# A change to a kernel

A Trainium2 kernel in Tile. Each change is traced through the code before it is run; then its result is given, and at the end why.

## The inputs

From the reference program:

~~~python
kernel_name = 'mk_conv_preact_d1_conv_nchw256_8b64b0'
def setup_inputs(seed: int = 0):
    np.random.seed(seed)
    _w = jnp.asarray
    def _rec_inputs():
        import jax
        import jax.numpy as jnp
        _gk = jax.random.key(seed)
        x = 7.22e-05 + 1 * jax.random.normal(jax.random.fold_in(_gk, 1), (32, 256, 32, 32), jnp.float32)
        return x
    x = _rec_inputs()
    def _L0_conv_setup():
        import jax, jax.numpy as jnp
        import numpy as np
        N_HEADS = 8
        EMBED_C = 256
        OUT_C = 256
        MASK_CENTER = True
        def _to_multihead(t):
            B, C, S = t.shape
            return jnp.transpose(t.reshape(B, N_HEADS, C // N_HEADS, S), (0, 1, 3, 2))
        key = jax.random.key(seed)
        ks = jax.random.split(key, 5)
        B, C, H, W = (32, 256, 32, 32)
        x = jax.random.normal(ks[0], (B, C, H, W), dtype=jnp.float32)
        s = 1.0 / np.sqrt(C)
        q_w = jax.random.normal(ks[1], (EMBED_C, C), dtype=jnp.float32) * s
        q_b = jax.random.normal(ks[2], (EMBED_C,), dtype=jnp.float32) * s
        kv_w = jax.random.normal(ks[3], (EMBED_C + OUT_C, C), dtype=jnp.float32) * s
        kv_b = jax.random.normal(ks[4], (EMBED_C + OUT_C,), dtype=jnp.float32) * s
        return {'x': x, 'q_w': q_w, 'q_b': q_b, 'kv_w': kv_w, 'kv_b': kv_b}
    _L0_conv_all = _L0_conv_setup()
    _L0_conv_in = {k: v for k, v in _L0_conv_all.items() if k in ('q_w', 'q_b', 'kv_w', 'kv_b', )}
    del _L0_conv_all
    return {
        "x": x,
        "L0_conv_q_w": _L0_conv_in["q_w"],
        "L0_conv_q_b": _L0_conv_in["q_b"],
        "L0_conv_kv_w": _L0_conv_in["kv_w"],
        "L0_conv_kv_b": _L0_conv_in["kv_b"],
    }
~~~

## The kernel

This version passes the check below.

~~~python
import math
from contextlib import ExitStack
import concourse.bass as bass
import concourse.tile as tile
from concourse import mybir
from concourse.masks import make_identity
from concourse._compat import with_exitstack
F32 = mybir.dt.float32
I32 = mybir.dt.int32
AF = mybir.ActivationFunctionType
ALU = mybir.AluOpType
AX = mybir.AxisListType
ENG = mybir.EngineType
PSUM = bass.MemoryType.PSUM
P = 128
HD = 32
CPG = 8
HALF = 512
MASKED = -10000.0
LOWEST = -1.0e30
SUM_MIN = 1.0e-20
SUM_MAX = 1.0e20
HALFBANK = HALF // 2
ROW = 64
@with_exitstack
def tile_norm_attention_residual(
    ctx: ExitStack,
    tc: tile.TileContext,
    x: bass.AP,
    q_w: bass.AP,
    q_b: bass.AP,
    kv_w: bass.AP,
    kv_b: bass.AP,
    out: bass.AP,
):
    nc = tc.nc
    B, C, H, W = x.shape
    S = H * W
    NG = C // P
    NB = S // P
    NH = S // HALF
    BPH = HALF // P
    SCALE = 1.0 / math.sqrt(HD)
    const = ctx.enter_context(tc.tile_pool(name="const", bufs=1))
    x_in = x.rearrange("b (g p) h w -> b p g (h w)", p=P)
    x_out = out.rearrange("b (g p) h w -> b p g (h w)", p=P)
    ident = const.tile([P, P], F32, name="ident")
    make_identity(nc, ident)
    ones = const.tile([P, 1], F32, name="ones")
    nc.gpsimd.memset(ones, 1.0)
    power = const.tile([P, NG], F32, name="power")
    nc.gpsimd.memset(power, -0.5)
    pick = const.tile([P, HD], F32, name="pick")
    nc.gpsimd.memset(pick, 1.0)
    avg = const.tile([P, P // CPG, CPG], F32, name="avg")
    nc.gpsimd.memset(avg, 1.0 / CPG)
    nc.gpsimd.affine_select(
        out=avg, in_=avg, pattern=[[-CPG, P // CPG], [0, CPG]],
        compare_op=ALU.is_ge, fill=0.0, base=0, channel_multiplier=1,
    )
    nc.gpsimd.affine_select(
        out=avg, in_=avg, pattern=[[CPG, P // CPG], [0, CPG]],
        compare_op=ALU.is_ge, fill=0.0, base=CPG - 1, channel_multiplier=-1,
    )
    avg = avg.rearrange("p a b -> p (a b)")
    in_range = const.tile([P, ROW], F32, name="in_range")
    nc.gpsimd.memset(in_range, 1.0)
    inv_last = const.tile([P, 4, HALF // HD], F32, name="inv_last")
    eps = const.tile([P, 1], F32, name="eps")
    nc.gpsimd.memset(eps, 1e-5)
    minus = const.tile([P, 1], F32, name="minus")
    nc.gpsimd.memset(minus, -1.0)
    pick_half = const.tile([P, HD // 4, 4], F32, name="pick_half")
    nc.gpsimd.memset(pick_half, 1.0)
    nc.gpsimd.affine_select(
        out=pick_half, in_=pick_half, pattern=[[0, HD // 4], [-HD, 4]],
        compare_op=ALU.is_ge, fill=0.0, base=0, channel_multiplier=1,
    )
    nc.gpsimd.affine_select(
        out=pick_half, in_=pick_half, pattern=[[0, HD // 4], [HD, 4]],
        compare_op=ALU.is_ge, fill=0.0, base=HD - 1, channel_multiplier=-1,
    )
    pick_half = pick_half.rearrange("p a b -> p (a b)")
    wT = const.tile([P, NG, 3 * C], F32, name="wT")
    qk_bias = const.tile([P, 2, NG], F32, name="qk_bias")
    v_bias_col = const.tile([P, NG], F32, name="v_bias_col")
    def unshifted():
        live = {}
        bank_free = tc.alloc_semaphore("bank_free")
        xpool = tc.alloc_tile_pool(name="xpool", bufs=4)
        def load(b):
            live["x", b] = xpool.tile([P, NG, S], F32, tag="x", name=f"x_{b}")
            for g in range(NG):
                nc.sync.dma_start(out=live["x", b][:, g, :], in_=x_in[b, :, g, :])
        load(0)
        work = tc.alloc_tile_pool(name="work", bufs=2)
        qkpool = tc.alloc_tile_pool(name="qkpool", bufs=3)
        epool = tc.alloc_tile_pool(name="epool", bufs=3)
        small = tc.alloc_tile_pool(name="small", bufs=2)
        dram = tc.alloc_tile_pool(name="dram", bufs=2, space=bass.MemoryType.DRAM)
        ps_s = tc.alloc_tile_pool(name="ps_s", bufs=3, space=PSUM)
        ps_o = tc.alloc_tile_pool(name="ps_o", bufs=1, space=PSUM)
        ps_m = tc.alloc_tile_pool(name="ps_m", bufs=1, space=PSUM)
        pools = [xpool, work, qkpool, epool, small, dram, ps_s, ps_o, ps_m]
        def misc(name):
            return ps_m.tile([P, HALF], F32, tag="misc", name=name)
        def load_weights():
            for n, w in enumerate((q_w, kv_w[0:C], kv_w[C : 2 * C])):
                live["wn", n] = epool.tile([P, 4, HALFBANK], F32, tag="eh", bufs=4, name=f"wn_{n}")[:, :NG, :C]
                nc.sync.dma_start(out=live["wn", n], in_=w.rearrange("(o p) c -> p o c", p=P))
            nc.sync.dma_start(out=qk_bias[:, 0, :], in_=q_b.rearrange("(g p) -> p g", p=P))
            nc.sync.dma_start(out=qk_bias[:, 1, :], in_=kv_b[0:C].rearrange("(g p) -> p g", p=P))
            nc.sync.dma_start(out=v_bias_col, in_=kv_b[C : 2 * C].rearrange("(g p) -> p g", p=P))
        def turn_weights(n):
            wn = live["wn", n]
            pt = ps_s.tile([P, 2, HALF], F32, tag="sT", name=f"wt_{n}")
            for cc in range(NG):
                for o in range(NG):
                    nc.tensor.transpose(pt[:, cc, o * P : (o + 1) * P], wn[:, o, cc * P : (cc + 1) * P], ident)
            nc.scalar.copy(wT[:, :, n * C : (n + 1) * C], pt[:, :, :C])
        def keep_busy(n):
            pt = ps_s.tile([P, 2, HALF], F32, tag="sT", name="busy")
            for _ in range(n):
                nc.tensor.matmul(pt[:, 0, :P], lhsT=ident, rhs=ident, start=True, stop=True)
        def spare(name):
            live["turn"] = live.get("turn", -1) + 1
            if live["turn"] in (1, 3, 5):
                return ps_o.tile([P, HALF], F32, tag="acc", name=name)
            return misc(name)
        def product(out, lhsT, rhs, start=True, stop=True):
            for c in range(P // HD):
                part = slice(HD * c, HD * (c + 1))
                nc.tensor.matmul(
                    out[part], lhsT=lhsT[:, part], rhs=rhs, start=start, stop=stop, skip_group_check=True
                )
        def norm_channels(b, g):
            if g == 0:
                live["mv", b] = small.tile([P, NG, 2], F32, tag="mv", name=f"mv_{b}")
            st = small.tile([P, NH, 6], F32, tag="st", name=f"st_{b}_{g}")
            for c in range(NH):
                nc.vector.bn_stats(st[:, c, :], live["x", b][:, g, c * HALF : (c + 1) * HALF])
            nc.vector.bn_aggr(live["mv", b][:, g, :], st)
        def norm_mean(b):
            mv = live["mv", b]
            pm = misc(f"pm_{b}")
            product(pm[:, :NG], avg, mv[:, :, 0])
            mean = small.tile([P, NG], F32, tag="mean", name=f"mean_{b}")
            nc.scalar.activation(mean, pm[:, :NG], AF.Identity, scale=-1.0)
            live["minus_mean", b], live["pm"] = mean, pm
        def norm_deviation(b):
            mv, minus_mean = live["mv", b], live["minus_mean", b]
            dev = small.tile([P, NG], F32, tag="dev", name=f"dev_{b}")
            if b == 0:
                nc.vector.tensor_sub(dev, mv[:, :, 0], live["pm"][:, :NG])
            else:
                nc.vector.tensor_add(dev, mv[:, :, 0], minus_mean)
            nc.vector.tensor_mul(dev, dev, dev)
            nc.vector.tensor_add(dev, dev, mv[:, :, 1])
            live["dev", b] = dev
        def norm_variance(b):
            pv = misc(f"pv_{b}")
            product(pv[:, :NG], avg, live.pop(("dev", b)))
            rstd = small.tile([P, NG], F32, tag="rstd", name=f"rstd_{b}")
            live["rstd", b] = rstd
            if b == 0:
                nc.vector.tensor_scalar_add(rstd, pv[:, :NG], 1e-5)
                return
            nc.scalar.activation(rstd, pv[:, :NG], AF.Identity, bias=eps)
        def norm_rstd(b):
            rstd = live["rstd", b]
            if b == 0:
                nc.gpsimd.tensor_tensor(rstd, rstd, power, ALU.pow)
                return
            nc.gpsimd.tensor_tensor(rstd, rstd, power, ALU.pow)
            live["shift", b] = small.tile([P, NG], F32, tag="shift", name=f"shift_{b}")
            nc.gpsimd.tensor_tensor(live["shift", b], live["minus_mean", b], rstd, ALU.mult)
        def norm_apply(b, hf, g):
            if (hf, g) == (0, 0):
                live["xn", b] = work.tile([P, NG, S], F32, tag="xn", name=f"xn_{b}")
            cols = slice(hf * HALF, (hf + 1) * HALF)
            xn, xt = live["xn", b][:, g, cols], live["x", b][:, g, cols]
            rstd = live["rstd", b][:, g : g + 1]
            if (b, hf, g) == (0, 0, 1):
                nc.scalar.activation(xn, live["less_mean"], AF.Identity, scale=rstd)
            elif b == 0:
                nc.vector.tensor_scalar(xn, xt, live["minus_mean", b][:, g : g + 1], rstd, ALU.add, ALU.mult)
            else:
                nc.scalar.activation(xn, xt, AF.Identity, bias=live["shift", b][:, g : g + 1], scale=rstd)
        def project_qk(b, g, n, hf):
            key = ("qk"[n], b, g)
            if hf == 0:
                live[key] = qkpool.tile([P, S], F32, tag="qk"[n], name=f"{'qk'[n]}_{b}_{g}")
            cols = slice(hf * HALF, (hf + 1) * HALF)
            pp = spare(f"pp_{b}_{g}_{n}_{hf}")
            for cc in range(NG):
                product(
                    pp, wT[:, cc, n * C + g * P : n * C + (g + 1) * P], live["xn", b][:, cc, cols],
                    start=cc == 0, stop=cc == NG - 1,
                )
            nc.scalar.activation(
                live[key][:, cols], pp, AF.Identity, bias=qk_bias[:, n, g : g + 1], scale=(SCALE, 1.0)[n],
            )
        def project_v(b, n):
            if n == 0:
                live["v", b] = work.tile([P, NB, C], F32, tag="v", name=f"v_{b}")
            pp = spare(f"ppv_{b}_{n}").rearrange("p (s c) -> p s c", c=C)
            for s in range(2):
                for cc in range(NG):
                    product(
                        pp[:, s, :], live["xn", b][:, cc, (2 * n + s) * P : (2 * n + s + 1) * P],
                        wT[:, cc, 2 * C : 3 * C], start=cc == 0, stop=cc == NG - 1,
                    )
            nc.scalar.copy(live["v", b][:, 2 * n : 2 * n + 2, :], pp)
        def projections(b):
            qk = [[lambda g=g, hf=hf, n=n: project_qk(b, g, n, hf) for n in range(2)] for g in range(NG) for hf in range(NH)]
            v = [lambda n=n: project_v(b, n) for n in range(NB // 2)]
            return qk[0] + v[:1] + qk[1][:1] + v[1:2] + qk[1][1:] + qk[2] + v[2:] + qk[3]
        def piece(g, hf, k, part=None):
            d = k - hf * BPH
            if d == 1:
                blocks = [(k, slice(P, HALF), slice(P, HALF)), (k + 2, slice(0, P), slice(3 * P, HALF))]
            elif d == 2:
                blocks = [(k, slice(0, HALFBANK), slice(HALFBANK, HALF))]
            elif part is not None:
                blocks = [(k, slice(0, HALFBANK), slice(part * HALFBANK, (part + 1) * HALFBANK))]
            else:
                blocks = [(k, slice(0, HALF), slice(0, HALF))]
            return g, hf, k, part, tuple(blocks)
        def scores_of(pc, pair, j, n=0):
            b, (g, hf, k, part, blocks) = pc
            rows = slice(HD * j, HD * (j + 1))
            kb, cols, of = blocks[n]
            return nc.tensor.matmul(
                pair[:, cols], lhsT=live["k", b, g][rows, kb * P : (kb + 1) * P],
                rhs=live["q", b, g][rows, hf * HALF + of.start : hf * HALF + of.stop],
                start=True, stop=True, skip_group_check=True,
            )
        def mask(pc, e, heads=slice(0, 4)):
            g, hf, k, part, blocks = pc
            if k < hf * BPH:
                return
            n = len(blocks)
            diagonal = e[:, heads, : n * P].rearrange("p j (n q) -> p j n q", q=P)
            nc.gpsimd.affine_select(
                out=diagonal, in_=diagonal, pattern=[[0, heads.stop - heads.start], [0, n], [1, P]],
                compare_op=ALU.is_gt, fill=0.0, base=0, channel_multiplier=-1,
            )
            if k == 0:
                nc.gpsimd.memset(e[0:1, heads, 0:1], 1.0)
        def scores(b, full, half):
            tag = "e0" if full[2] == 0 else "e"
            name = f"{b}_{full[0]}_{full[1]}_{full[2]}"
            e = epool.tile([P, 4, HALF], F32, tag=tag, bufs=4 if tag == "e0" else 3, name=f"{tag}_{name}")
            eh = epool.tile([P, 4, HALFBANK], F32, tag="eh", bufs=4, name=f"eh_{name}")
            pairs = [ps_s.tile([P, 2, HALF], F32, tag="sT", name=f"sT_{name}_{a}") for a in range(3)]
            short = pairs[2].rearrange("p bank (n q) -> p bank n q", n=2)
            last = b == B - 1 and full[:2] == (NG - 1, NH - 1) and half[2] == NB - 2
            short_of = lambda heads, n: [scores_of((b, half), short[:, j % 2, n, :], j) for j in heads]
            long_of = lambda heads, n: [scores_of((b, full), pairs[j // 2][:, j % 2, :], j, n) for j in heads]
            if not last:
                first = short_of((2, 3), 1)
                for n in range(len(full[4])):
                    long_of(range(4), n)
            else:
                long_of(range(4), 0)
                long_of((0, 1), 1)
                first = short_of((2, 3), 1)
                long_of((2, 3), 1)
            for ins in first:
                ins.then_inc(bank_free, 1)
                tc.no_tile_sem_insts.add(ins.ins.name)
            live["free"] = live.get("free", 0) + len(first)
            wait = nc.tensor.wait_ge(bank_free, live["free"])
            for ins in first:
                tc.declare_no_dep(wait.ins, ins.ins, reason="the semaphore orders them")
            for j in range(2):
                lo = scores_of((b, half), short[:, j, 0, :], j)
                for ins in first:
                    tc.declare_no_dep(lo.ins, ins.ins, reason="the semaphore orders them")
            for a in range(3):
                if a == 2:
                    exp = nc.scalar.activation(eh.rearrange("p (n bank) q -> p bank n q", n=2), short, AF.Exp)
                else:
                    nc.scalar.activation(e[:, 2 * a : 2 * a + 2, :], pairs[a], AF.Exp)
            for ins in first:
                tc.add_to_no_dep_group(f"first_{name}", ins.ins)
                tc.add_to_no_dep_group("first", ins.ins)
            tc.declare_no_dep(exp.ins, group=f"first_{name}", reason="through the last two products")
            tc.declare_fence(exp.ins, group=f"first_{name}")
            for heads in (range(2), range(2, 4)) if last else (range(4),):
                mask(full, e, slice(heads.start, heads.stop))
            mask(half, eh)
            live["e", b, full], live["e", b, half] = e, eh
        def values(b, pc, summed=True):
            g, hf, k, part, blocks = pc
            first, last = k == 0, k == hf * BPH + (1 if hf == 0 else 2)
            e = live.pop(("e", b, pc))
            if not summed:
                live["e", pc] = e
            if first:
                live["acc"] = ps_o.tile([P, HALF], F32, tag="acc", name=f"acc_{b}_{g}_{hf}")
                live["sum", b, g, hf] = e
            acc = live["acc"]
            for kb, cols, of in blocks:
                for j in range(4):
                    h = 4 * g + j
                    nc.tensor.matmul(
                        acc[HD * j : HD * (j + 1), of], lhsT=live["v", b][:, kb, h * HD : (h + 1) * HD],
                        rhs=e[:, j, cols], start=first, stop=last, skip_group_check=True,
                    )
                if not summed:
                    continue
                if not first:
                    total = live["sum", b, g, hf]
                    nc.vector.tensor_add(total[:, :, of], total[:, :, of], e[:, :, cols])
            if last and (b, g, hf) == (B - 1, NG - 1, NH - 1):
                live["num", b, NH * g + hf] = acc
            elif last:
                num = work.tile([P, HALF], F32, tag="num", bufs=8, name=f"num_{b}_{g}_{hf}")
                nc.scalar.copy(num, acc)
                live["num", b, NH * g + hf] = num
        def fold(b, n, rows):
            total = live["sum", b, *divmod(n, NH)]
            if (n, rows) == (1, HD):
                nc.gpsimd.drain()
            nc.gpsimd.dma_start(out=total[:rows], in_=total[rows : 2 * rows], accum_op=ALU.add)
        def stack(b, n):
            if n == 0:
                live["folded", b] = work.tile([P, 4, HALF], F32, tag="folded", bufs=1, name=f"folded_{b}")
            total = live.pop(("sum", b, *divmod(n, NH)))
            nc.sync.dma_start(out=live["folded", b][n * HD : (n + 1) * HD], in_=total[:HD])
        def sum_folded(b, heads):
            if heads.start == 0:
                live["rows", b] = small.tile([P, ROW], F32, tag="rows", name=f"rows_{b}")
            for j in heads:
                turned = small.tile([P, HALF], F32, tag="turned", bufs=1, name=f"turned_{b}_{j}")
                nc.vector.transpose(turned, live["folded", b][:, j, :])
                nc.vector.tensor_reduce(
                    live["rows", b][:, j * HALF // HD : (j + 1) * HALF // HD],
                    turned.rearrange("p (k r) -> p k r", r=HD), AX.X, ALU.add,
                )
        def sum_keys(pd, e, cols, of, start=True, stop=True, pick=pick):
            for j in range(4):
                nc.tensor.matmul(
                    pd[HD * j : HD * (j + 1), of], lhsT=pick, rhs=e[:, j, cols],
                    start=start, stop=stop, skip_group_check=True,
                )
        def sums(n, pcs, more=True):
            start = ("pd", n) not in live
            if start:
                live["pd", n] = misc(f"pd_{n}")
            for k, e in enumerate(pcs):
                if e is None:
                    e, blocks = live.pop(("sum", B - 1, *divmod(n, NH))), ((None, slice(0, HALF), slice(0, HALF)),)
                else:
                    e, blocks = live.pop(("e", e)) if ("e", e) in live else live["e", B - 1, e], e[4]
                for kb, cols, of in blocks:
                    sum_keys(live["pd", n], e, cols, of, start and k == 0, k == len(pcs) - 1 and not more)
            if n == 3:
                live["den", n] = live["pd", n]
            elif not more:
                live["den", n] = small.tile([P, HALF], F32, tag="den", bufs=2, name=f"den_{n}")
                nc.scalar.copy(live["den", n], live["pd", n])
        def check(rows, least, most):
            ok = in_range[:, : rows.shape[1]]
            nc.vector.scalar_tensor_tensor(ok, rows, least, ok, ALU.is_ge, ALU.mult)
            nc.vector.scalar_tensor_tensor(ok, rows, most, ok, ALU.is_le, ALU.mult)
        def check_inverses(inv):
            check(inv, 1.0 / SUM_MAX, 1.0 / SUM_MIN)
        def invert(b):
            rows = live["rows", b]
            check(rows, SUM_MIN, SUM_MAX)
            inv = small.tile([P, ROW], F32, tag="inv", name=f"inv_{b}")
            nc.vector.reciprocal(inv, rows)
            turned = small.tile([P, ROW], F32, tag="inv_turned", bufs=1, name=f"inv_turned_{b}")
            nc.vector.transpose(turned, inv)
            spread = dram.tile([2, 4, 2, HALF], F32, tag="inv", name=f"inverses_{b}")
            nc.sync.dma_start(
                out=spread.rearrange("a n j (m c) -> (n j m) a c", c=HD), in_=turned.rearrange("p (a c) -> p a c", a=2),
            )
            live["rb", b] = work.tile([P, 4, HALF], F32, tag="rb", bufs=1, name=f"rb_{b}")
            for h in range(4):
                nc.sync.dma_start(
                    out=live["rb", b][h * HD : (h + 1) * HD],
                    in_=spread[h // 2, :, h % 2, :].unsqueeze(0).broadcast_to([HD, 4, HALF]),
                )
        def invert_late(b):
            pd = misc(f"pd_{b}")
            every = slice(0, HALF)
            sum_keys(pd, live["folded", b], every, every, pick=pick_half)
            turned = small.tile([P, HALF], F32, tag="turned", bufs=1, name=f"turned_{b}")
            nc.vector.transpose(turned, pd)
            inv = small.tile([P, HALF // HD, 4], F32, tag="inv", name=f"inv_{b}")
            nc.vector.reciprocal(inv, turned.rearrange("p (k r) -> p k r", r=HD)[:, :, :4])
            back = small.tile([P, HALF], F32, tag="den", bufs=2, name=f"back_{b}")
            nc.vector.transpose(
                back.rearrange("p (k a n) -> p k a n", a=HD // 4, n=4),
                inv.unsqueeze(2).broadcast_to([P, HALF // HD, HD // 4, 4]),
            )
            live["rb", b] = work.tile([P, 4, HALF], F32, tag="rb", bufs=1, name=f"rb_{b}")
            for m in range(4):
                nc.sync.dma_start(out=live["rb", b][m::4], in_=back)
            check_inverses(inv.rearrange("p k n -> p (k n)"))
        def invert_here(b, n, within=slice(0, HALF)):
            if ("rb", b) not in live:
                live["rb", b] = work.tile([P, 4, HALF], F32, tag="folded", bufs=1, name="rb_last")
            k = (within.stop - within.start) // HD
            turned = small.tile([P, HALF], F32, tag="turned", bufs=1, name=f"turned_{b}_{n}_{within.start}")[:, : k * HD]
            nc.vector.transpose(turned, live["den", n][:, within])
            inv = inv_last[:, n, within.start // HD : within.stop // HD]
            nc.vector.reciprocal(inv, turned.rearrange("p (k r) -> p k r", r=HD)[:, :, 0])
            nc.vector.transpose(
                live["rb", b][:, n, within].rearrange("p (k r) -> p k r", r=HD),
                inv.unsqueeze(2).broadcast_to([P, k, HD]),
            )
        def finish(b, n, within=slice(0, HALF)):
            g, hf = divmod(n, NH)
            cols = slice(hf * HALF + within.start, hf * HALF + within.stop)
            num, rb, xt = live["num", b, n], live["rb", b][:, n, within], live["x", b]
            nc.vector.tensor_mul(rb, num[:, within], rb)
            nc.vector.scalar_tensor_tensor(rb, rb, v_bias_col[:, g : g + 1], xt[:, g, cols], ALU.add, ALU.add)
            if cols.start == 0:
                nc.vector.tensor_copy(rb[:, 0:1], xt[:, g, 0:1])
            nc.sync.dma_start(out=x_out[b, :, g, cols], in_=rb)
        def end_last(b):
            both = [slice(c * HALFBANK, (c + 1) * HALFBANK) for c in range(2)]
            for part in both:
                invert_here(b, 3, part)
            finish(b, 3, both[0])
            check_inverses(inv_last[:, 3])
            worst = const.tile([P, 1], F32, name="worst")
            nc.vector.tensor_reduce(worst, in_range, AX.X, ALU.min)
            pc = ps_s.tile([P, 2, HALF], F32, tag="sT", name="pc")[0:1, 0, 0:1]
            nc.tensor.matmul(pc, lhsT=ones, rhs=ones, start=True, stop=False)
            nc.tensor.matmul(pc, lhsT=worst, rhs=minus, start=False, stop=True)
            outside = const.tile([1, 1], I32, name="outside")
            nc.scalar.copy(outside, pc)
            finish(b, 3, both[1])
            return outside
        visits, products = [], []
        for g in range(NG):
            f = [[piece(g, 0, k) for k in range(3)], [piece(g, 1, k) for k in range(7)]]
            h = {(k, n): piece(g, 1, k, n) for k in (1, 2) for n in range(2)}
            visits += [
                (f[0][0], f[0][2]), (f[0][1], h[1, 0]), (f[1][0], h[1, 1]),
                (f[1][3], h[2, 0]), (f[1][4], h[2, 1]), (f[1][5], f[1][6]),
            ]
            products += [
                (f[0][0], f[0][2]), (f[0][1],), (f[1][0], h[1, 0], h[1, 1]),
                (f[1][3], h[2, 0]), (f[1][4], h[2, 1]), (f[1][5], f[1][6]),
            ]
        by_pe = [pc for n in (9, 10, 11) for pc in products[n]]
        N = len(visits)
        at, after = {}, {}
        def when(i, f, where=at):
            where.setdefault(i, []).append(f)
        def prepare(b, whens):
            for n, f in zip(whens, [
                lambda: norm_channels(b, 0), lambda: norm_channels(b, 1), lambda: norm_mean(b),
                lambda: norm_deviation(b), lambda: norm_variance(b), lambda: norm_rstd(b),
            ] + [lambda hf=hf, g=g: norm_apply(b, hf, g) for hf in range(NH) for g in range(NG)]):
                if n is None:
                    f()
                else:
                    when(n, f, after)
        PROJECT = (-5, -4, -3, -2, -1, 0, 1, 2, 3, 4, 5, 6)
        PREPARE = (-16, -15, -9, -9, -8, -8, -7, -6, -5, -3)
        SUMS = (3, 7, 9, 13)
        FINISH = (N + 13, N + 13, N + 14, N + 15)
        every = range(4)
        with tc.manual_schedule(engines={ENG.PE, ENG.Activation, ENG.DVE, ENG.Pool}):
            load_weights()
            if B > 1:
                load(1)
            junk = small.tile([P, 1], F32, tag="most", name="junk")
            nc.scalar.activation(junk, ones, AF.Exp)
            keep_busy(16)
            for g in range(NG):
                norm_channels(0, g)
            norm_mean(0)
            live["less_mean"] = work.tile([P, 4, HALF], F32, tag="folded", bufs=1, name="less_mean")[:, 0, :]
            nc.scalar.activation(
                live["less_mean"], live["x", 0][:, 1, :HALF], AF.Identity, bias=live["minus_mean", 0][:, 1:2]
            )
            turn_weights(0)
            norm_deviation(0)
            norm_variance(0)
            norm_rstd(0)
            for hf in range(NH):
                for g in range(NG):
                    norm_apply(0, hf, g)
                if hf == 0:
                    for n in (1, 2):
                        turn_weights(n)
                    keep_busy(3)
                    nc.vector.tensor_scalar_mul(qk_bias[:, 0, :], qk_bias[:, 0, :], SCALE)
            units = projections(0)
            for n, f in zip((None, None, None, 0, 0, 0) + PROJECT[6:], units):
                if n is None:
                    f()
                else:
                    when(n, f)
            if B > 1:
                prepare(1, (None, None, 0, 1, 2, 2, 3, 4, 5, 7))
            for b in range(B):
                first, last = b * N, b == B - 1
                if b >= 1:
                    for n, f in zip(PROJECT if not last else PROJECT[:-1] + (8,), projections(b)):
                        when(first + n, f)
                if b >= 2:
                    when(max(first - 2 * N + 6, 0), lambda b=b: load(b))
                    prepare(b, [first + n for n in PREPARE])
                if not last:
                    for n in every:
                        v = first + SUMS[n]
                        when(v, lambda b=b, n=n: fold(b, n, 2 * HD), after)
                        when(v + 2, lambda b=b, n=n: fold(b, n, HD), after)
                        when(v + 4, lambda b=b, n=n: stack(b, n))
                    late = b == B - 2
                    v = first + N
                    if late:
                        when(v + 5, lambda b=b: invert_late(b), after)
                    else:
                        when(v + 6, lambda b=b: sum_folded(b, every[:2]), after)
                        when(v + 7, lambda b=b: sum_folded(b, every[2:]), after)
                        when(v + 8, lambda b=b: invert(b))
                    for n in every:
                        v = first + (N + 8 + n // 2 if late else FINISH[n])
                        when(v, lambda b=b, n=n: finish(b, n), after)
                else:
                    when(first + 3, lambda: sums(0, [None], False), after)
                    when(first + 8, lambda: sums(1, [None], False), after)
                    when(first + 10, lambda: sums(2, [None], False), after)
                    when(first + 6, lambda b=b: invert_here(b, 0), after)
                    when(first + 7, lambda b=b: finish(b, 0), after)
                    when(first + 9, lambda b=b: invert_here(b, 1), after)
                    when(first + 10, lambda b=b: finish(b, 1), after)
                    when(first + 11, lambda b=b: invert_here(b, 2), after)
                    when(first + 11, lambda b=b: finish(b, 2), after)
                    when(first + 11, lambda: check_inverses(inv_last[:, :3].rearrange("p n k -> p (n k)")), after)
            for i in range(B * N + 1):
                if i < B * N:
                    scores(i // N, *visits[i % N])
                for f in at.pop(i, ()):
                    f()
                pcs = products[(i - 1) % N] if i else ()
                if i == B * N:
                    sums(3, pcs, False)
                if i == B * N - 1:
                    sums(3, [None, *products[9]])
                for pc in pcs:
                    values((i - 1) // N, pc, i <= (B - 1) * N or pc not in by_pe)
                if i == B * N - 1:
                    sums(3, pcs)
                for f in after.pop(i, ()):
                    f()
            assert not at and not after
            outside = end_last(B - 1)
        for p in reversed(pools):
            p.release()
        for ins in nc.cur_bb.bb.instructions:
            if "TilePoolBoundary op=release" in ins.concise():
                tc.declare_no_dep(ins, group="first", reason="exponentials behind them are waited for")
        return outside
    def shifted():
        with ExitStack() as inner:
            pool = inner.enter_context(tc.tile_pool(name="g_pool", bufs=1))
            z = pool.tile([P, NG, S], F32, name="z")
            nc.gpsimd.memset(z, 1e29)
            nc.sync.dma_start(out=x_out[0], in_=z)
    outside = unshifted()
    again = nc.values_load(outside[0:1, 0:1], min_val=0, max_val=P)
    with tc.If(again > 0):
        shifted()
_INS = ["x", "L0_conv_q_w", "L0_conv_q_b", "L0_conv_kv_w", "L0_conv_kv_b"]
def kernel(**inputs):
    import numpy as _np
    import concourse.bacc as _bacc
    import concourse.tile as _tile
    from concourse import mybir as _mybir
    from concourse.bass_utils import run_bass_kernel_spmd as _run
    nc = _bacc.Bacc("TRN2", target_bir_lowering=False, num_devices=1)
    arrays, args = {}, []
    for name in _INS:
        a = _np.ascontiguousarray(inputs[name])
        arrays[f"in_{name}_dram"] = a
        args.append(nc.dram_tensor(f"in_{name}_dram", a.shape, _mybir.dt.from_np(a.dtype), kind="ExternalInput").ap())
    shape = inputs["x"].shape
    args.append(nc.dram_tensor("out_0_dram", shape, _mybir.dt.float32, kind="ExternalOutput").ap())
    with _tile.TileContext(nc) as tc:
        tile_norm_attention_residual(tc, *args)
    r = _run(nc, [arrays], core_ids=[0])
    return r.results[0]["out_0_dram"]
~~~

## The check

Each version is built for the chip and then run in the instruction-level simulator with its race detector on. The run must end, and the outputs must be finite and agree with the reference within bounds. A version can fail by a data race, a semaphore race, a deadlock, NaN or inf, wrong values, a read of memory that it has not written, or a refusal by the build. The simulator fills memory that was never written with NaN and refuses most reads of bytes that still belong to an earlier tile. Tile gives a tile its slot at its first write; tiles of one tag take their slots in the order in which the code first writes them, while other ready work may be reordered; a deadlock over slots is found when the kernel is built. The race detector takes semaphore waits and drains, with what follows from them, as order. Queue order serves between TensorE's matmuls and transposes, except in the row-tile case below; on another engine it does not order a compute instruction's write after an earlier compute instruction's read, whatever the distance. It also counts as data races, when nothing orders them, two engines on one PSUM bank and 32-partition quadrant, reads included; two matmuls from different row tiles of one tiling mode into one bank and quadrant; and two Pool instructions in which different Q7 cores both read or both write the same 16 partitions, the cores being counted from each operand's start partition. A wait on an engine's compute instruction covers its earlier compute instructions. Most reads of SBUF or PSUM bytes last written under another tensor's name are refused, padding included.

## Change 1, to the kernel above

~~~diff
--- before.py
+++ after.py
@@ -68,8 +68,6 @@
     inv_last = const.tile([P, 4, HALF // HD], F32, name="inv_last")
     eps = const.tile([P, 1], F32, name="eps")
     nc.gpsimd.memset(eps, 1e-5)
-    minus = const.tile([P, 1], F32, name="minus")
-    nc.gpsimd.memset(minus, -1.0)
     pick_half = const.tile([P, HD // 4, 4], F32, name="pick_half")
     nc.gpsimd.memset(pick_half, 1.0)
     nc.gpsimd.affine_select(
@@ -427,15 +425,14 @@
             for part in both:
                 invert_here(b, 3, part)
             finish(b, 3, both[0])
-            check_inverses(inv_last[:, 3])
+            check_inverses(inv_last.rearrange("p n k -> p (n k)"))
             worst = const.tile([P, 1], F32, name="worst")
             nc.vector.tensor_reduce(worst, in_range, AX.X, ALU.min)
             pc = ps_s.tile([P, 2, HALF], F32, tag="sT", name="pc")[0:1, 0, 0:1]
-            nc.tensor.matmul(pc, lhsT=ones, rhs=ones, start=True, stop=False)
-            nc.tensor.matmul(pc, lhsT=worst, rhs=minus, start=False, stop=True)
+            nc.tensor.matmul(pc, lhsT=worst, rhs=ones, start=True, stop=True)
+            finish(b, 3, both[1])
             outside = const.tile([1, 1], I32, name="outside")
-            nc.scalar.copy(outside, pc)
-            finish(b, 3, both[1])
+            nc.vector.tensor_scalar(outside, pc, -1.0, float(P), ALU.mult, ALU.add)
             return outside
         visits, products = [], []
         for g in range(NG):
@@ -449,7 +446,7 @@
                 (f[0][0], f[0][2]), (f[0][1],), (f[1][0], h[1, 0], h[1, 1]),
                 (f[1][3], h[2, 0]), (f[1][4], h[2, 1]), (f[1][5], f[1][6]),
             ]
-        by_pe = [pc for n in (9, 10, 11) for pc in products[n]]
+        by_pe = [pc for n, m in ((9, 1), (10, 2), (11, 2)) for pc in products[n][:m]]
         N = len(visits)
         at, after = {}, {}
         def when(i, f, where=at):
@@ -511,33 +508,32 @@
                     when(max(first - 2 * N + 6, 0), lambda b=b: load(b))
                     prepare(b, [first + n for n in PREPARE])
                 if not last:
+                    late = b == B - 2
                     for n in every:
                         v = first + SUMS[n]
                         when(v, lambda b=b, n=n: fold(b, n, 2 * HD), after)
                         when(v + 2, lambda b=b, n=n: fold(b, n, HD), after)
-                        when(v + 4, lambda b=b, n=n: stack(b, n))
-                    late = b == B - 2
+                        when(v + (3 if late else 4), lambda b=b, n=n: stack(b, n))
                     v = first + N
                     if late:
-                        when(v + 5, lambda b=b: invert_late(b), after)
+                        when(v + 4, lambda b=b: invert_late(b), after)
                     else:
                         when(v + 6, lambda b=b: sum_folded(b, every[:2]), after)
                         when(v + 7, lambda b=b: sum_folded(b, every[2:]), after)
                         when(v + 8, lambda b=b: invert(b))
                     for n in every:
-                        v = first + (N + 8 + n // 2 if late else FINISH[n])
+                        v = first + (N + 7 + n // 2 if late else FINISH[n] - (b == B - 3))
                         when(v, lambda b=b, n=n: finish(b, n), after)
                 else:
                     when(first + 3, lambda: sums(0, [None], False), after)
                     when(first + 8, lambda: sums(1, [None], False), after)
                     when(first + 10, lambda: sums(2, [None], False), after)
-                    when(first + 6, lambda b=b: invert_here(b, 0), after)
-                    when(first + 7, lambda b=b: finish(b, 0), after)
+                    when(first + 5, lambda b=b: invert_here(b, 0), after)
+                    when(first + 6, lambda b=b: finish(b, 0), after)
                     when(first + 9, lambda b=b: invert_here(b, 1), after)
                     when(first + 10, lambda b=b: finish(b, 1), after)
                     when(first + 11, lambda b=b: invert_here(b, 2), after)
                     when(first + 11, lambda b=b: finish(b, 2), after)
-                    when(first + 11, lambda: check_inverses(inv_last[:, :3].rearrange("p n k -> p (n k)")), after)
             for i in range(B * N + 1):
                 if i < B * N:
                     scores(i // N, *visits[i % N])
@@ -547,11 +543,12 @@
                 if i == B * N:
                     sums(3, pcs, False)
                 if i == B * N - 1:
-                    sums(3, [None, *products[9]])
-                for pc in pcs:
+                    sums(3, products[9][:1])
+                late = {B * N - 1: pcs[:1], B * N: [products[10][1], *pcs]}
+                for pc in late.get(i, pcs):
                     values((i - 1) // N, pc, i <= (B - 1) * N or pc not in by_pe)
                 if i == B * N - 1:
-                    sums(3, pcs)
+                    sums(3, [*pcs, None])
                 for f in after.pop(i, ()):
                     f()
             assert not at and not after
@@ -565,9 +562,129 @@
     def shifted():
         with ExitStack() as inner:
             pool = inner.enter_context(tc.tile_pool(name="g_pool", bufs=1))
-            z = pool.tile([P, NG, S], F32, name="z")
-            nc.gpsimd.memset(z, 1e29)
-            nc.sync.dma_start(out=x_out[0], in_=z)
+            ps = inner.enter_context(tc.tile_pool(name="g_ps", bufs=1, space=PSUM))
+            v_bias = pool.tile([P, C], F32, name="v_bias")
+            nc.gpsimd.dma_start(out=v_bias, in_=kv_b[C : 2 * C].rearrange("(o c) -> o c", o=1).broadcast_to([P, C]))
+            masked_bias = pool.tile([P, 1], F32, name="masked_bias")
+            nc.gpsimd.memset(masked_bias, MASKED)
+            hidden_i = pool.tile([P, NB], I32, name="hidden_i")
+            nc.gpsimd.iota(hidden_i, pattern=[[-P, NB]], base=S, channel_multiplier=-1)
+            hidden = pool.tile([P, NB], F32, name="hidden")
+            nc.gpsimd.tensor_copy(hidden, hidden_i)
+            mask = pool.tile([P, 2 * S], F32, name="mask")
+            nc.gpsimd.memset(mask, 0.0)
+            nc.gpsimd.affine_select(
+                out=mask, in_=mask, pattern=[[-1, 2 * S]],
+                compare_op=ALU.is_gt, fill=LOWEST, base=S, channel_multiplier=1,
+            )
+            head_rows = pool.tile([P, 4], F32, name="head_rows")
+            nc.gpsimd.memset(head_rows, 1.0)
+            nc.gpsimd.affine_select(
+                out=head_rows, in_=head_rows, pattern=[[-HD, 4]],
+                compare_op=ALU.is_ge, fill=0.0, base=0, channel_multiplier=1,
+            )
+            nc.gpsimd.affine_select(
+                out=head_rows, in_=head_rows, pattern=[[HD, 4]],
+                compare_op=ALU.is_ge, fill=0.0, base=HD - 1, channel_multiplier=-1,
+            )
+            head_cols = pool.tile([P, 4 * P], F32, name="head_cols")
+            nc.gpsimd.memset(head_cols, 0.0)
+            for j in range(4):
+                nc.gpsimd.memset(head_cols[:, j * (P + HD) : j * (P + HD) + HD], 1.0)
+            with tc.For_i(0, B, 1) as b:
+                xt = pool.tile([P, NG, S], F32, name="g_x")
+                nc.gpsimd.dma_start(out=xt, in_=x_in[bass.ds(b, 1)].rearrange("o p g s -> p (o g) s"))
+                mv = pool.tile([P, NG, 2], F32, name="g_mv")
+                for g in range(NG):
+                    st = pool.tile([P, NH, 6], F32, name="g_st")
+                    for c in range(NH):
+                        nc.vector.bn_stats(st[:, c, :], xt[:, g, c * HALF : (c + 1) * HALF])
+                    nc.vector.bn_aggr(mv[:, g, :], st)
+                pp = ps.tile([P, HALF], F32, name="g_pp")
+                nc.tensor.matmul(pp[:, :NG], lhsT=avg, rhs=mv[:, :, 0], start=True, stop=True)
+                mean = pool.tile([P, NG], F32, name="g_mean")
+                nc.scalar.activation(mean, pp[:, :NG], AF.Identity, scale=-1.0)
+                dev = pool.tile([P, NG], F32, name="g_dev")
+                nc.gpsimd.tensor_tensor(dev, mv[:, :, 0], mean, ALU.add)
+                nc.gpsimd.tensor_tensor(dev, dev, dev, ALU.mult)
+                nc.gpsimd.tensor_tensor(dev, dev, mv[:, :, 1], ALU.add)
+                nc.tensor.matmul(pp[:, :NG], lhsT=avg, rhs=dev, start=True, stop=True)
+                rstd = pool.tile([P, NG], F32, name="g_rstd")
+                nc.scalar.activation(rstd, pp[:, :NG], AF.Identity, bias=eps)
+                nc.gpsimd.tensor_tensor(rstd, rstd, power, ALU.pow)
+                xn = pool.tile([P, NG, S], F32, name="g_xn")
+                for g in range(NG):
+                    nc.vector.tensor_scalar(
+                        xn[:, g, :], xt[:, g, :], mean[:, g : g + 1], rstd[:, g : g + 1], ALU.add, ALU.mult
+                    )
+                v = pool.tile([P, NB * C], F32, name="g_v")
+                still = pool.tile([P, NG, P], F32, name="g_still")
+                for k in range(NB):
+                    for cc in range(NG):
+                        nc.tensor.matmul(
+                            pp[:, :C], lhsT=xn[:, cc, k * P : (k + 1) * P], rhs=wT[:, cc, 2 * C : 3 * C],
+                            start=cc == 0, stop=cc == NG - 1,
+                        )
+                    nc.vector.tensor_add(v[:, k * C : (k + 1) * C], pp[:, :C], v_bias)
+                y = pool.tile([P, NG * S], F32, name="g_y")
+                nc.gpsimd.tensor_copy(y, xt.rearrange("p g s -> p (g s)"))
+                with tc.For_i(0, NG, 1) as g:
+                    qk = pool.tile([P, 2 * S], F32, name="g_qk")
+                    for n in range(2):
+                        nc.gpsimd.tensor_copy(still, wT[:, :, bass.ds(n * C + g * P, P)])
+                        for hf in range(NH):
+                            for cc in range(NG):
+                                nc.tensor.matmul(
+                                    pp, lhsT=still[:, cc, :], rhs=xn[:, cc, hf * HALF : (hf + 1) * HALF],
+                                    start=cc == 0, stop=cc == NG - 1,
+                                )
+                            nc.scalar.activation(
+                                qk[:, n * S + hf * HALF : n * S + (hf + 1) * HALF], pp, AF.Identity,
+                                bias=qk_bias[:, n, bass.ds(g, 1)], scale=(SCALE, 1.0)[n],
+                            )
+                    vg = pool.tile([P, NB, P], F32, name="g_vg")
+                    nc.gpsimd.tensor_copy(vg, v.rearrange("p (k c) -> p k c", c=C)[:, :, bass.ds(g * P, P)])
+                    with tc.For_i(0, NB, 1) as i, tc.For_i(0, 4, 1) as j:
+                        qj = pool.tile([P, P], F32, name="g_qj")
+                        nc.scalar.activation(qj, qk[:, bass.ds(i * P, P)], AF.Identity, scale=head_rows[:, bass.ds(j, 1)])
+                        sc = ps.tile([P, S], F32, name="g_sc")
+                        for hf in range(NH):
+                            nc.tensor.matmul(
+                                sc[:, hf * HALF : (hf + 1) * HALF], lhsT=qj,
+                                rhs=qk[:, S + hf * HALF : S + (hf + 1) * HALF], start=True, stop=True,
+                            )
+                        e = pool.tile([P, S], F32, name="g_e")
+                        nc.vector.tensor_add(e, sc, mask[:, bass.ds(S - i * P, S)])
+                        shift = pool.tile([P, 1], F32, name="g_shift")
+                        nc.vector.tensor_reduce(shift, e, AX.X, ALU.max)
+                        nc.vector.tensor_scalar(shift, shift, -1.0, -MASKED, ALU.mult, ALU.min)
+                        rest = pool.tile([P, 1], F32, name="g_rest")
+                        nc.scalar.activation(rest, shift, AF.Exp, bias=masked_bias)
+                        nc.gpsimd.tensor_tensor(rest, rest, hidden[:, bass.ds(i, 1)], ALU.mult)
+                        total = pool.tile([P, 1], F32, name="g_total")
+                        nc.scalar.activation(e, e, AF.Exp, bias=shift, accum_out=total)
+                        nc.gpsimd.tensor_tensor(total, total, rest, ALU.add)
+                        nc.vector.reciprocal(total, total)
+                        nc.scalar.activation(e, e, AF.Identity, scale=total)
+                        vj = pool.tile([P, NB, P], F32, name="g_vj")
+                        nc.gpsimd.tensor_tensor(
+                            vj, vg, head_cols[:, bass.ds(j * P, P)].unsqueeze(1).broadcast_to([P, NB, P]), ALU.mult
+                        )
+                        pt = ps.tile([P, S], F32, name="g_pt")
+                        for k in range(NB):
+                            nc.tensor.transpose(pt[:, k * P : (k + 1) * P], e[:, k * P : (k + 1) * P], ident)
+                        eT = pool.tile([P, S], F32, name="g_eT")
+                        nc.scalar.copy(eT, pt)
+                        acc = ps.tile([P, P], F32, name="g_acc")
+                        for k in range(NB):
+                            nc.tensor.matmul(
+                                acc, lhsT=vj[:, k, :], rhs=eT[:, k * P : (k + 1) * P], start=k == 0, stop=k == NB - 1,
+                            )
+                        cols = bass.ds(g * S + i * P, P)
+                        nc.vector.tensor_add(y[:, cols], y[:, cols], acc)
+                nc.gpsimd.dma_start(
+                    out=x_out[bass.ds(b, 1)].rearrange("o p g s -> p (o g) s"), in_=y.rearrange("p (g s) -> p g s", g=NG)
+                )
     outside = unshifted()
     again = nc.values_load(outside[0:1, 0:1], min_val=0, max_val=P)
     with tc.If(again > 0):
~~~

### Trace

1. The diff in order.
 - `minus` is removed from const.
 - `end_last`: one check over all of `inv_last`; one matmul into `pc` (tag sT); `finish` of the last half moves ahead; `outside` is written by VectorE.
 - `by_pe` loses `h[2,0]`.
 - Batch B-2: `stack` moves to v+3, `invert_late` to N+4, its `finish` to N+7. Batch B-3 finishes one visit earlier.
 - Last batch: `invert_here(0)` at 5, `finish(0)` at 6; the check at 11 is dropped.
 - Loop tail: order of `sums(3, …)` and `values` changes; `h[2,1]` is delayed to i = B*N.
 - `shifted()` is rewritten as a full fallback with nested loops, pools `g_pool` and `g_ps`.

2. `minus` was read only by the removed second matmul, so no dangling name remains. `inv_last` is [128, 4, 16], flattened to [128, 64], and `in_range` is [128, 64]. Are all four n written before the check? `invert_here` runs at offsets 5, 9 and 11 and, for n=3, as two halves of k=8 just before the check. All 64 columns are written.

3. `worst` is 1.0 when every test holds, so `pc` = 128 and `outside` = 128·(-1)+128 = 0, exact, and the `If` is skipped. If any partition fails, the result is positive. VectorE has one PSUM input and writes int32 in SBUF, which the Trainium skill's PSUM page allows. `pc` takes an sT slot, whose previous ScalarE exponentials must finish before the PE write; VectorE then follows the PE. The other late VectorE reads, `pd_3` and `acc`, are in other pools' banks. No collision appears.

4. Tail sums. With (i-1) mod 12, i = B*N-2 has `products[9]` = (f13, h20), B*N-1 has (f14, h21), B*N has (f15, f16).
 - i = B*N-2: f13 is unsummed and kept under `("e", f13)`. h20 is now summed: `of` is 0:256 and its `e` tile is [P, 4, 256], so the add into the total is well shaped.
 - i = B*N-1: `sums(3, products[9][:1])` opens pd with f13, whose block is all 512 columns in each of four column strips, with start set. The whole bank is therefore begun, as it was by the total. `values` then takes f14 only.
 - `sums(3, [*pcs, None])`: f14 is under its kept key. Is h21 available, since its `values` has not run? The else branch reads `live["e", B - 1, e]`, set by `scores` for visit 10 = (f14, h21). It is not popped there. `None` pops the total, which now holds f10, h10, h11, h20.
 - i = B*N: `sums(3, pcs, False)` adds f15 and f16; `values` runs h21, f15, f16.
 Each of the nine contributions is counted once: f10, h10, h11, h20 by the total; f13, f14, h21, f15, f16 by PE. Does a later `values` need the popped total? All three are in `by_pe`, so `continue` skips the lookup.

5. The numerator: h21 has k=2, neither first nor last, and f16 (k=6) is still the final matmul and still yields `live["num", b, 3]`. The `late` dict is built at every i; at i=0 `pcs` is () and both slices work. The earlier boolean `late` is not captured by any lambda.

6. Does keeping h21 longer starve tag eh (4 slots)? Visits 8 to 11 use h11, h20, h21, f16; f16 replaces h10 of visit 7, released after products[8] at i = B*N-3. Nothing allocates eh later. Tag e has f13, f14, f15 in three slots, the last replacing visit 7's f01, consumed at offset 8. No cycle.

7. Batch B-2 folding. n=0: folds at 3 and 5 (after), stack at 6 (at). n=3: folds at 13 and 15, stack at 16, `invert_late` at 16 in `after`. Each stack follows its second fold in code, so the pop of `("sum", …)` is not early, and tile dependencies order the DMA.
 Tag folded has one slot. `folded_{B-3}` is still read by VectorE at offsets 6 and 7 in `after`, whereas `folded_{B-2}` is first written by the stack at offset 6. Can this lock? The writer is a sync DMA waiting for release; the two VectorE reads need only B-3's stacks, issued earlier. The n=0 total sits in an e0 slot, and four e0 tiles are made per batch, so its slot is wanted only at offset 12. The wait ends after offset 7's reads.

8. `rb_last` shares tag folded and is first written by `invert_here(B-1, 0)` at 5 after; the last read of `folded_{B-2}` is the PE sum in `invert_late` at 4 after. Had `invert_late` stayed at 5 this order would be closer, but 4 precedes 5. Tag den: den_0 at 3, back at 4, den_0 read at 5, den_1 at 8, den_2 at 10: two slots suffice. misc (one bank) runs pd_0 at 3, `invert_late`'s pd at 4, pd_1 at 8, pd_2 at 10, pd_3 at 11, each read before the next is needed.

9. Tag rb has one slot: B-3 finishes at last-batch offsets 0, 0, 1, 2, before `invert_late` writes at 4. B-2 finishes at 7, 7, 8, 8 and its nums exist. `finish(B-1, 0)` at 6 has its numerator from offset 2.

10. `shifted()`. Static build matters, since the branch is skipped. PSUM: pp 1, sc 2, pt 2, acc 1 = 6 banks. SBUF is about 70 KiB after the large pools are released. GpSimd instructions touch only SBUF; PSUM is read by ScalarE and VectorE; `tensor_add(e, sc, mask…)` and the other adds have one PSUM input. Every matmul output is at most 512 columns in one bank. Dtype casts are on GpSimd copies, not on DMAs.
 Slices: `S - i * P` spans 128 to 1024, plus 1024 stays within 2048; `n * C + g * P` + 128 ends at 512 at most for q and k. `qk_bias` q part is already scaled, matching `scale=(SCALE, 1.0)[n]`. Whether the builder has registers for four nested loops inside an `If` is not shown.

11. Forecast: the riskiest access is the early `folded_{B-2}` write against pending reads of `folded_{B-3}`, closed by the one-slot tag and by reads that depend on nothing behind that DMA. The tail sums count every piece once. The remaining doubt is how the build takes the nested dynamic loops. A pass is expected.

Verdict before the run: it passes the check (chance of passing: 78 in 100).

### Result

The version passed the check.

## Why change 1 passed

A near version read memory that it had not written, or went out of bounds:

~~~text
RuntimeError: Attempt to read data for sbuf tensor folded_30_19527 (id: 1588) accessed memory that's potentially conflicting with
  - folded_29_18899 (line 327, id: 1538)
~~~

From that version to this one (the hunks that bear on the fault; 3 others are left out):

~~~diff
--- before.py
+++ after.py
@@ -513,10 +509,10 @@
                     prepare(b, [first + n for n in PREPARE])
                 if not last:
+                    late = b == B - 2
                     for n in every:
                         v = first + SUMS[n]
                         when(v, lambda b=b, n=n: fold(b, n, 2 * HD), after)
                         when(v + 2, lambda b=b, n=n: fold(b, n, HD), after)
-                        when(v + 4, lambda b=b, n=n: stack(b, n))
-                    late = b == B - 2
+                        when(v + (3 if late else 4), lambda b=b, n=n: stack(b, n))
                     v = first + N
                     if late:
~~~

The narrowest place is the softmax sum of batch B-2. `folded_30` (B is 32) is filled by four stacks, each writing 32 partitions, and `sum_keys(pd, live["folded", b], every, every, pick=pick_half)` in `invert_late` reads all 128.

With `SUMS = (3, 7, 9, 13)`, the line `when(v + (3 if late else 4), ...)` puts the stacks at offsets 6, 10, 12 and 16. `invert_late` runs at N + 4 = 16 in `after`, and visit 16's `at` calls come first. The last stack is therefore traced before the read, and Tile makes the matmuls wait for its DMA. It still follows its second fold, at 15 in `after`.

The near version stacked at v + 4, so n = 3 came at 17. The stack hunk leaves `invert_late` unchanged, so it was still at 16. The matmuls were then traced before partitions 96 to 127 of `folded_30` had a writer. The single `folded` slot still held `folded_29` there, and the message names exactly that pair. That the conflicting bytes were those partitions is likely; the message prints none.

The rule, from the check and the code: of a tile's writes, a read gets a dependency from Tile only on those traced before it, and most reads of bytes last written under another tensor's name are refused. In the kernel before the change, v + 4 was safe because `invert_late` stood at N + 5 = 17, also in `after`.

On a chip. No chip run of this version is shown, and a pass in the simulator leaves that open.

The trace in hindsight. The forecast was right. Step 7 decides it: "n=3: folds at 13 and 15, stack at 16, `invert_late` at 16 in `after`" is the order that matters. The step draws from it only that the pop is not early and that tile dependencies order the DMA, and step 11 names the slot handover as the riskiest access instead of the last stack before the full read.

Step 7 is false in "the two VectorE reads need only B-3's stacks": each transpose also needs the single `turned` slot, freed by the preceding VectorE reduction. The conclusion stands.

Step 8 omits that `spare` also takes misc, so its bank check is incomplete.

The pass settles step 10's doubt: the build accepts the four nested loops inside the `If`. Values in `shifted()` were not run if the branch was skipped, as step 3 expects.

To carry over. When a reader of a tile filled in parts moves one visit earlier, recompute the visit of the last part's writer, and whether it sits in `at` or `after`, so that every writer is still traced before the read.
